# A change to a kernel

A Trainium2 kernel in raw Bass. Each change is traced through the code before it is run; then its result is given, and at the end why.

## The inputs

From the reference program:

~~~python
kernel_name = 'mk_gnn_ffn_d2_gnn_r16_6b0e25'
~~~

The reference program's inputs, by name, type and shape:

~~~text
x: float32 [1250, 768]
src: int32 [40000]
dst: int32 [40000]
L0_gnn_W1s: float32 [768, 768]
L0_gnn_b1s: float32 [768]
L0_gnn_W1d: float32 [768, 768]
L0_gnn_b1d: float32 [768]
L0_gnn_attn1: float32 [8, 96]
L0_gnn_ln1_w: float32 [768]
L0_gnn_ln1_b: float32 [768]
L0_gnn_Wos: float32 [768, 768]
L0_gnn_bos: float32 [768]
L0_gnn_Wod: float32 [768, 768]
L0_gnn_bod: float32 [768]
L0_gnn_attno: float32 [1, 768]
L0_gnn_lno_w: float32 [768]
L0_gnn_lno_b: float32 [768]
L0_ffn_phi: float32 [768, 32, 32]
L0_ffn_scale: float32 [1]
L0_ffn_w1: float32 [32, 768, 192]
L0_ffn_b1: float32 [32, 192]
L0_ffn_w2: float32 [32, 192, 768]
L0_ffn_b2: float32 [32, 768]
L1_gnn_W1: float32 [768, 768]
L1_gnn_b1: float32 [768]
L1_gnn_W2: float32 [768, 768]
L1_gnn_b2: float32 [768]
L1_ffn_router_w: float32 [768, 8]
L1_ffn_router_b: float32 [8]
L1_ffn_w1: float32 [8, 768, 1152]
L1_ffn_b1: float32 [8, 1152]
L1_ffn_w2: float32 [8, 1152, 768]
L1_ffn_b2: float32 [8, 768]
~~~

## The kernel

This version passes the check below. Parts that the changes do not touch are left out, as marked.

~~~python
from contextlib import ExitStack
import concourse.bass as bass
from concourse import mybir
ALU = mybir.AluOpType
ACT = mybir.ActivationFunctionType
AX = mybir.AxisListType
F32 = mybir.dt.float32
I32 = mybir.dt.int32
U32 = mybir.dt.uint32
FR = mybir.dt.float32r
F16, BF16 = mybir.dt.float16, mybir.dt.bfloat16
U16 = mybir.dt.uint16
P = 128
NODES, D = 1250, 768
NB = -(-NODES // P)
ROWS = NB * P
LAST = NODES - (NB - 1) * P
KD = D // P
EDGES = 40000
WIDE, NARROW = 4, P // 4
WIDE_GROUPS = -(-EDGES // (P * WIDE))
# ... lines 22 to 24 left out
TILES = WIDE_GROUPS * WIDE
TQ = TILES // 4
NEAR = P // 2
NEAR_BLOCKS = -(-NODES // NEAR)
NEAR_VISITS = -(-EDGES // P) + NEAR_BLOCKS - 1
VQ = NEAR_VISITS // 4
PAIR_VISITS = -(-EDGES // (2 * P)) + NB - 1
NONE = -5.0
LENT = NB - 1
HALF = D // 2
NEG = -1.0e30
NO_NODE = 4096
HEADS = 8
BANK = 512
ds = bass.ds
def bcast(ap, axis, n):
    new = ap.unsqueeze(axis)
    shape = list(new.shape)
    shape[axis] = n
    return new.broadcast_to(shape)
class Chain:
    def __init__(self, eng, sem):
        self.eng, self.sem, self.base, self.i, self.per, self.n = eng, sem, 0, None, 0, 0
# ... lines 48 to 60 left out
class Scope(ExitStack):
# ... lines 62 to 69 left out
    def sb(self, name, shape, dt=F32):
        return self.enter_context(self.nc.sbuf_tensor(f"{self.name}_{name}", shape, dt))
    def ps(self, name, shape):
        return self.enter_context(self.nc.psum_tensor(f"{self.name}_{name}", shape, F32))
    def sem(self, name):
        self.sems.append(self.nc.alloc_semaphore(f"{self.name}_{name}"))
        return self.sems[-1]
# ... lines 77 to 81 left out
def blk(t, b):
    return t[:, ds(b, 1), :].squeeze(1)
def layer_norms(nc, dve, chain, H, X, W, weight=None, bias=None, row=None, dealt=False, scale=None, st=None):
    if st is None:
        st = W.st
# ... lines 87 to 91 left out
        last = nc.vector.bn_aggr(W.mv[:, b, :], st[:, b])
# ... lines 93 to 106 left out
        to, at = H[:, b, :], X[:, b, 0:D]
        if dealt:
            to, at = to.rearrange("p (k q) -> p k q", k=KD), at.rearrange("p (q k) -> p k q", k=KD)
        last = nc.vector.tensor_scalar(to, at, W.mv[:, b, 0:1], W.rstd[:, b:b + 1], ALU.subtract, ALU.mult)
# ... lines 111 to 118 left out
        self.st, self.mv = c.sb("st", [P, NB, 2, 6]), c.sb("mv", [P, NB, 2])
# ... lines 120 to 134 left out
def setup(nc, R, x, src, dst):
    EARLY = 3
    LISTS = ((1, 6, NEAR_VISITS), (2, 7, PAIR_VISITS), (WIDE, 5, WIDE_VISITS))
    with Scope(nc, "set") as c:
        rows = c.sb("rows", [TQ, 2, 4, P], I32)
# ... lines 140 to 146 left out
        before = [c.sb(f"before{n}", [TQ, 4, visits], BF16) for n, (_, _, visits) in enumerate(LISTS)]
# ... lines 148 to 155 left out
        turned = c.ps("turned", [P, 2, 4, P])
# ... lines 157 to 159 left out
        psL = c.ps("near_dst", [P, 4, P])
# ... lines 161 to 163 left out
        W = Roots(c)
# ... lines 165 to 167 left out
        s_gi, s_id, s_iota, s_cast, s_v = (c.sem(n) for n in ("gi", "ident", "iota", "cast", "v"))
        s_before, s_units, s_hot, s_lists, s_local = (c.sem(n) for n in ("before", "units", "hot", "listed", "local"))
# ... lines 170 to 325 left out
def project(nc, R, name, weights, table, biases, attn, heads):
    hd, he = D // heads, head_width(heads)
    width = heads * he
    with Scope(nc, name) as c:
        w = [c.sb("w0", [P, KD, D]), R.X[:, 0:KD, :]]
        bias = [c.sb(f"bias{j}", [P, D]) for j in range(2)]
        at = c.sb("attn", [P, D])
        rows = c.sb("rows", [P, D])
        rowsT = [c.sb(f"rowsT{s}", [P, KD, P]) for s in range(2)]
# ... lines 335 to 337 left out
        psT = [c.ps(f"psT{s}", [P, 2, BANK]) for s in range(2)]
        psO = [c.ps(f"psO{j}", [P, 2, BANK]) for j in range(2)]
        s_w, s_b, s_v = [c.sem(f"weights{j}") for j in range(2)], c.sem("biases"), c.sem("v")
        s_rows, s_turn, s_turned, s_mm, s_taken, s_out, s_store = (c.sem(x) for x in ("rows", "turn", "turned", "mm", "taken", "out", "store"))
# ... lines 342 to 382 left out
        def _(dve):
# ... lines 384 to 392 left out
            for r in (high_, low_):
                cols = byhead(r[:].bitcast(F32))
# ... lines 395 to 433 left out
        def _(pe):
            def turn(b, s):
                pe.wait_ge(s_rows, b + 1)
                pe.wait_ge(s_turned, b + 1)
                for k in range(KD):
                    last = nc.tensor.transpose(psT[s][:, k // 3, (k % 3) * P:(k % 3 + 1) * P], rows[:, k * P:(k + 1) * P], R.ident[:])
                last.then_inc(s_turn, 1)
            def multiply(b, s):
                pe.wait_ge(s_turned, b + 3)
                for j in range(2):
                    pe.wait_ge(s_w[j], 16 * KD)
                    for a in range(2):
                        pe.wait_ge(s_taken, b * 4 + j * 2 + a + 1)
                        for k in range(KD):
                            last = nc.tensor.matmul(psO[j][:, a, 0:HALF], rowsT[s][:, k, :], w[j][:, k, a * HALF:(a + 1) * HALF],
                                                    start=(k == 0), stop=(k == KD - 1))
                        last.then_inc(s_mm, 1)
# ... lines 451 to 459 left out
def logits(nc, R, name, fs, attn, heads):
# ... lines 461 to 469 left out
    with Scope(nc, name) as c:
# ... lines 471 to 473 left out
        one = c.sb("one", [P, 1])
# ... lines 475 to 477 left out
        s_at, s_v, s_one, s_z = c.sem("attn"), c.sem("v"), c.sem("one"), c.sem("z")
        s_g = [c.sem(f"g{k}") for k in range(RING)]
        s_d = [c.sem(f"d{s}") for s in range(2)]
        s_away, s_spread, s_mm, s_part, s_sum = (c.sem(x) for x in ("away", "spread", "mm", "part", "sum"))
# ... lines 482 to 529 left out
        def _(dve):
# ... lines 531 to 545 left out
            def reduce(n, j):
                k = j % 4
                for h in range(lone):
                    lo, hi = h * he, (h + 1) * he
# ... lines 550 to 589 left out
            for j in range(4):
                visit(BATCHES * 4 - 4 + j, j, PAIRS, BATCHES - 1)
def edge_softmax(nc, R, name, heads, summed):
    W = P + 2
    with Scope(nc, name) as c:
        S = c.sb("S", [VQ, 4, heads, W])
        pen = c.sb("pen", [VQ, 2, 4, heads, W])
        run = c.sb("run", [VQ, 2, heads, W])
        sides = c.sb("sides", [VQ, 4, 4, heads])
        rowsd = c.sb("rowsd", [heads, 4, NEAR_VISITS])
# ... lines 600 to 611 stand in the diff
            turn = R.turn
            strip, s_strip, s_eye = c.sb("strip", [P, 2 * ROWS - P], F16), c.sem("strip"), c.sem("eye")
        block = c.enter_context(nc.Block())
        if not summed:
            @block.sync
            def _(sp):
                sp.wait_ge(s_strip, 2)
                for b in range(NB):
                    sp.dma_start(R.eye[b * P:(b + 1) * P, :], strip[:, (NB - 1 - b) * P:(NB - 1 - b) * P + ROWS]).then_inc(s_eye, 16)
                sp.wait_ge(s_eye, 16 * NB)
        @block.tensor
        def _(pe):
# ... lines 624 to 630 stand in the diff
            for j in range(4):
                for q in range(4):
                    last = nc.tensor.transpose(psR[:, j, q * VQ:(q + 1) * VQ], sides[:, q, j, :], R.ident[0:VQ, 0:VQ])
            last.then_inc(s_rows, 1)
            pe.wait_ge(s_carry, 1)
            for j in range(2):
# ... lines 637 to 665 stand in the diff
                nc.gpsimd.iota(numbers[:], [[1, TILES]], 0, 0, allow_small_or_imprecise_dtypes=True).then_inc(s_numbers, 1)
                pool.wait_ge(s_blank, 1)
                for b in range(NB):
                    nc.gpsimd.tensor_copy(R.counts[:, b, b * P:(b + 1) * P], R.ident[:]).then_inc(s_empty, 1)
            else:
# ... lines 671 to 676 stand in the diff
            flat = "p h w -> p (h w)"
            def scans():
# ... lines 679 to 693 stand in the diff
                nc.vector.tensor_copy(pen[:, 0, q, :, 2:P + 1], bcast(same, 1, heads))
                chain(nc.vector.tensor_copy(pen[:, 1, q, :, 1:P], bcast(same, 1, heads)))
            nc.vector.memset(pen[:, 0, :, :, 0:1], NEG)
            chain(nc.vector.memset(pen[:, 1, :, :, P + 1:W], NEG))
            nc.vector.memset(S[:, :, :, 0:1], NEG)
# ... lines 699 to 715 stand in the diff
                nc.vector.tensor_copy(sides[:, q, 0, :], run[:, 0, :, P:P + 1].squeeze(2))
                chain(nc.vector.tensor_copy(sides[:, q, 1, :], run[:, 1, :, 1:2].squeeze(2)))
            dve.sem_inc(s_side, 1)
            if summed:
                nc.vector.memset(R.counts[:], 0).then_inc(s_blank, 1)
            dve.wait_ge(s_rows, 1)
            chain(nc.vector.tensor_copy(rowsd[:], psR[:, :, 0:NEAR_VISITS]))
            last, first, dfirst, dlast = (rowsd[:, j, :] for j in range(4))
            whole, cont, nocont = a[:, 0, :], a[:, 1, :], a[:, 2, :]
            T1 = NEAR_VISITS - 1
# ... lines 726 to 734 left out
            chain(nc.vector.tensor_tensor_scan(seen[:, 1, ::-1], a[:, 4, ::-1], first[:, ::-1], NEG, ALU.add, ALU.max))
            nc.vector.memset(carry[:, 0, 0:1], NEG)
            chain(nc.vector.memset(carry[:, 1, T1:NEAR_VISITS], NEG))
            nc.vector.tensor_tensor(carry[:, 0, 1:NEAR_VISITS], seen[:, 0, 0:T1], a[:, 2, 0:T1], ALU.add)
            chain(nc.vector.tensor_tensor(carry[:, 1, 0:T1], seen[:, 1, 1:NEAR_VISITS], a[:, 2, 0:T1], ALU.add))
            dve.sem_inc(s_carry, 1)
            dve.wait_ge(s_back, 1)
            back = psC[0:VQ, 0:8 * heads].rearrange("p (j q h) -> p j q h", j=2, q=4)
            nc.vector.tensor_copy(S[:, :, :, 0:1], back[:, 0].unsqueeze(3))
            chain(nc.vector.tensor_copy(S[:, :, :, P + 1:W], back[:, 1].unsqueeze(3)))
# ... lines 745 to 752 stand in the diff
    cuts = [(0, width // 2), (width // 2, cols)]
    he = width // heads
    RING, DEEP = 8, 4
    LOOPS = PAIR_VISITS // DEEP
    TAIL = PAIR_VISITS - LOOPS * DEEP
    with Scope(nc, name) as c:
        g = c.sb("g", [P, RING, cols])
        sel = c.sb("sel", [P, DEEP, 2, P], FR)
        psO = [c.ps(f"psO{s}", [P, 2, BANK]) for s in range(DEEP)]
        s_v, s_zero = c.sem("v"), c.sem("zero")
        s_g = [c.sem(f"g{j}") for j in range(RING)]
        s_w = [c.sem(f"w{k}") for k in range(2)]
        s_mm, s_sel, s_add = c.sem("mm"), c.sem("sel"), c.sem("add")
# ... lines 766 to 776 left out
        def _(dve):
# ... lines 778 to 783 left out
            def make(v, j, i):
                dve.wait_ge(s_mm, v * 2 + 2)
                nc.vector.tensor_tensor(sel[:, j], bcast(R.nodes[:, 0:P], 1, 2), bcast(R.pair_dst[:, ds(v * 2, 2)], 2, P), ALU.is_equal).then_inc(s_sel, 1)
                rows = g[:, j * 2, 0:width].rearrange("p (h e) -> p h e", h=heads)
                dve.wait_ge(s_g[j * 2], i * 16 + 16)
                nc.vector.tensor_tensor(rows, rows, R.L[:, :, ds(v * 2, 1)].broadcast_to([P, heads, he]), ALU.mult).then_inc(s_w[0], 1)
            def add(v, j):
# ... lines 791 to 793 left out
                for a, (lo, hi) in enumerate(cuts):
                    acc = R.acc[:, ds(b, 1), lo:hi].squeeze(1)
                    nc.vector.tensor_tensor(acc, acc, psO[j][:, a, 0:hi - lo], ALU.add).then_inc(s_add, 1)
# ... lines 797 to 805 left out
            dve.wait_ge(s_add, PAIR_VISITS * 2 + 8)
        @block.scalar
        def _(act):
            def weigh(v, j, i):
# ... lines 810 to 813 left out
                last.then_inc(s_w[1], 1)
# ... lines 815 to 834 left out
def edge_sums(nc, R, name, table, rows, x, room):
    UP = 2.0 ** 15
    DEEP = 4
    BATCH = NB // 2
    fetches, by_scalar = (2, 1, 2, 2), (1, 1, 1, 0)
    SCALAR = sum(by_scalar)
    with Scope(nc, name) as c:
        nodes, one = c.sb("nodes", [P, ROWS], F16), c.sb("one", [P, 1])
# ... lines 843 to 849 left out
        psC = [c.ps(f"psC{j}", [P, 2, BANK]) for j in range(DEEP)]
        s_v, s_nodes, s_cast, s_minus, s_away, s_eq, s_sel, s_pick, s_mm = (
            c.sem(n) for n in ("v", "nodes", "cast", "minus", "away", "eq", "sel", "pick", "mm"))
        s_part, s_add, s_rows, s_x = c.sem("part"), c.sem("add"), c.sem("rows"), c.sem("x")
# ... lines 854 to 948 left out
        def _(pe):
            def multiply(i, j):
                v, n = i * DEEP + j, fetches[j]
                pe.wait_ge(s_add, v + 1)
                pe.wait_ge(s_sel, v + 1)
                if by_scalar[j]:
                    pe.wait_ge(s_pick, i * SCALAR + j + 2)
                pe.wait_ge(s_fetched[j], (i + 1) * 16 * n)
                for b in range(NB):
                    to = psC[j][:, b // BATCH, b % BATCH * 3 * NARROW:(b % BATCH + 1) * 3 * NARROW]
                    for k in range(WIDE):
                        own = pick[j][:, k, b * P:(b + 1) * P] if k < WIDE - n else fetched[j][:, k - WIDE + n, b * P:(b + 1) * P]
                        last = nc.tensor.matmul(to, own, sel[:, j, k].rearrange("p k q -> p (k q)"), start=(k == 0), stop=(k == WIDE - 1))
                last.then_inc(s_mm, 1)
# ... lines 963 to 967 left out
def finish_project(nc, R, name, heads, acc, weight, bias, weights, table, biases, attn):
# ... lines 969 to 971 left out
    with Scope(nc, name) as c:
        W = Roots(c)
# ... lines 974 to 977 left out
        plus, at, rows = [R.X[:, KD + j, :] for j in range(2)], R.X[:, KD + 2, :], c.sb("rows", [P, D])
        rowsT = [c.sb(f"rowsT{s}", [P, KD, P]) for s in range(2)]
# ... lines 980 to 982 left out
        psT = [c.ps(f"psT{s}", [P, 2, BANK]) for s in range(2)]
        psO = [c.ps(f"psO{j}", [P, 2, BANK]) for j in range(2)]
        s_ln, s_w, s_b, s_v = c.sem("norm"), [c.sem(f"weights{j}") for j in range(2)], c.sem("biases"), c.sem("v")
        s_low, s_exp, s_side, s_done, s_val, s_root, s_normed = (c.sem(x) for x in ("low", "exp", "side", "done", "variance", "rooted", "normed"))
        s_rows, s_turn, s_turned, s_mm, s_taken, s_out, s_store = (c.sem(x) for x in ("rows", "turn", "turned", "mm", "taken", "out", "store"))
# ... lines 988 to 1015 left out
        def _(act):
# ... lines 1017 to 1031 left out
            def turned(b):
                act.wait_ge(s_turn, b + 1)
                if b >= 2:
                    act.wait_ge(s_mm, (b - 1) * 4)
                nc.scalar.copy(rowsT[b % 2][:].rearrange("p (a k) q -> p a (k q)", a=2), psT[b % 2][:, :, 0:HALF]).then_inc(s_turned, 1)
# ... lines 1037 to 1052 left out
        def _(dve):
# ... lines 1054 to 1057 left out
            for r in (high, low):
                cols = r[:].bitcast(F32)
# ... lines 1060 to 1142 left out
            def turn(b):
                pe.wait_ge(s_rows, b + 1)
                if b >= 2:
                    pe.wait_ge(s_turned, b - 1)
                for k in range(KD):
                    last = nc.tensor.transpose(psT[b % 2][:, k // 3, (k % 3) * P:(k % 3 + 1) * P], rows[:, k * P:(k + 1) * P], R.ident[:])
                last.then_inc(s_turn, 1)
            def multiply(b, j):
                pe.wait_ge(s_turned, b + 1)
                if b == 0:
                    pe.wait_ge(s_w[j], 16 * KD)
                for a in range(2):
                    if b:
                        pe.wait_ge(s_taken, (b - 1) * 4 + j * 2 + a + 1)
                    for k in range(KD):
                        last = nc.tensor.matmul(psO[j][:, a, 0:HALF], rowsT[b % 2][:, k, :], w[j][:, k, a * HALF:(a + 1) * HALF], start=(k == 0), stop=(k == KD - 1))
                    last.then_inc(s_mm, 1)
# ... lines 1160 to 1165 left out
EXPERTS, SLOTS, HID = 32, 32, 192
# ... lines 1167 to 1176 left out
        st, mv, mv1 = c.sb("st", [P, NB, 2, 6]), c.sb("mv", [P, NB, 2]), c.sb("mv1", [P, NB, 2])
        val, root, rstd, part = (c.sb(x, [P, NB]) for x in ("val", "root", "rstd", "part"))
        ones = c.sb("ones", [P, P])
        rowsT = [c.sb(f"rowsT{s}", [P, KD, P]) for s in range(2)]
        gm, rm, gs = c.sb("gm", [P, 2, EXPERTS, 1]), c.sb("rm", [P, 2]), c.sb("gs", [P, 2, EXPERTS, 1])
        psM = [c.ps(f"psM{s}", [P, 2, BANK]) for s in range(2)]
        psT = c.ps("psT", [P, 2, BANK])
        psL = c.ps("psL", [P, 2, BANK])
        logits_of = [psM[0] if b in (5, 7, 9) else psL for b in range(NB)]
        turned_of = [psM[1] if b in (6, 8) else psT for b in range(NB)]
        s_load, s_store, s_plus, s_const, s_v = (c.sem(x) for x in ("load", "store", "plus", "const", "v"))
        s_mix, s_den, s_side, s_taken, s_elu, s_sum, s_used = (c.sem(x) for x in ("mix", "den", "side", "taken", "elu", "sum", "used"))
        s_val, s_root, s_sq, s_norm, s_nval, s_nroot, s_inv, s_ph = (c.sem(x) for x in ("val", "root", "sq", "norm", "nval", "nroot", "inv", "ph"))
        s_rows, s_turn, s_turned, s_mm, s_sub, s_exp = (c.sem(x) for x in ("rows", "turn", "turned", "mm", "sub", "exp"))
        s_phi = c.sem("phi")
        inverse, spare = squares
        flat = "p a e -> p (a e)"
# ... lines 1194 to 1229 left out
            def turned(b):
                act.wait_ge(s_turn, b + 1)
                if b >= 2:
                    act.wait_ge(s_mm, b - 1)
                nc.scalar.copy(rowsT[b % 2][:].rearrange("p (a k) q -> p a (k q)", a=2), turned_of[b][:, :, 0:HALF]).then_inc(s_turned, 1)
# ... lines 1235 to 1363 left out
            def turn(b):
                pe.wait_ge(s_rows, b + 1)
                before = [j for j in range(b) if turned_of[j] is turned_of[b]]
                if before:
                    pe.wait_ge(s_turned, before[-1] + 1)
                if turned_of[b] is psM[1]:
                    pe.wait_ge(s_taken, NB)
                for k in range(KD):
                    last = nc.tensor.transpose(turned_of[b][:, k // 3, (k % 3) * P:(k % 3 + 1) * P], normed[b][:, k * P:(k + 1) * P], R.ident[:])
                last.then_inc(s_turn, 1)
            def multiply(b):
                pe.wait_ge(s_turned, b + 1)
                if b == 0:
                    pe.wait_ge(s_ph, KD)
                if logits_of[b] is psM[0]:
                    pe.wait_ge(s_taken, NB - 1)
                before = [j for j in range(b) if logits_of[j] is logits_of[b]]
                if before:
                    pe.wait_ge(s_exp, before[-1] * 2 + 1)
                for a in range(2):
                    for k in range(KD):
                        last = nc.tensor.matmul(logits_of[b][:, a, :], rowsT[b % 2][:, k, :], ph[:, k, a * BANK:(a + 1) * BANK], start=(k == 0), stop=(k == KD - 1))
                last.then_inc(s_mm, 1)
# ... lines 1387 to 1409 left out
        ps = [c.ps(f"ps{j}", [P, BANK]) for j in range(4)]
        s_mm, s_copy = c.sem("mm"), c.sem("copy")
# ... lines 1412 to 1431 left out
def soft_experts(nc, R, name, hidden_weights, b1, w2, b2, slotsT, eo, room, h, comb):
    G, SHARED = EXPERTS // 4, P // 2
    with Scope(nc, name) as c:
# ... lines 1435 to 1440 left out
        psT = c.ps("psT", [P, 3, P])
        psE = [c.ps(f"psE{s}", [P, 2, BANK]) for s in range(2)]
        s_w2, s_b1, s_b2 = [c.sem(f"w2{s}") for s in range(2)], c.sem("b1"), c.sem("b2")
        s_h, s_biased, s_gelu, s_turn, s_turned, s_e, s_out, s_zero = (c.sem(x) for x in ("h", "biased", "gelu", "turn", "turned", "e", "out", "zero"))
# ... lines 1445 to 1458 left out
        def _(act):
# ... lines 1460 to 1468 left out
            for g in range(G):
# ... lines 1470 to 1476 left out
                for odd in range(2):
                    half = slice(odd * SHARED, (odd + 1) * SHARED)
                    for rows, m, n in ((slice(0, P), 0, odd), (half, 1, 2)):
                        to, at = (t.rearrange("p (a b q) -> p a b q", a=2, b=2)[:, :, odd, :] for t in (hT[rows, m, :], psT[rows, n, :]))
# ... lines 1481 to 1555 left out
        s_mm, s_add, s_stats = (c.sem(x) for x in ("mm", "add", "stats"))
# ... lines 1557 to 1587 left out
def norm_counted(nc, R, name, st):
    with Scope(nc, name) as c:
        W = Roots(c)
        s_v, s_row = c.sem("v"), c.sem("row")
# ... lines 1592 to 1601 left out
def gcn_layers(nc, R, name, layers):
    GROUPS = ((0, 7), (7, 9), (9, 10))
    CHUNKS = ((0, 4), (4, 7), (7, 10))
    STRIP = slice(P - 32, P)
    MANY = 2048.0
    with Scope(nc, name) as c:
# ... lines 1608 to 1612 left out
        bias = [room[:, (NB + KD) * D:(NB + KD) * D + HALF], c.sb("bias", [P, HALF])[:]]
# ... lines 1614 to 1620 left out
        s_v, s_ones, s_const, s_count, s_low, s_many, s_rank, s_take, s_excess = (
            c.sem(x) for x in ("v", "ones", "const", "count", "low", "many", "rank", "take", "excess"))
        s_took, s_copied_rows, s_filled, s_mix, s_turned, s_mm, s_taken, s_out, s_high = (
            c.sem(x) for x in ("took", "copied_rows", "filled", "mix", "turned", "mm", "taken", "out", "high"))
        mv, val, root, rstd, sq = c.sb("mv", [P, NB, 2]), many, place, total, upto
        s_w, s_b, s_x = c.sem("weights"), c.sem("bias"), c.sem("x")
# ... lines 1627 to 1762 left out
        def _(pe):
# ... lines 1764 to 1780 left out
            def rank():
# ... lines 1782 to 1784 left out
                nc.tensor.matmul(psO[:, 1, 0:NB], ones, many[:], start=True, stop=True).then_inc(s_rank, 1)
            def first_mixes(n):
                lo, hi = CHUNKS[0]
# ... lines 1788 to 1810 left out
                for k in range(KD):
                    mix(k, NB - 1, R.high, lo, hi)
                    mix(k, NB - 1, R.low, lo, hi, stop=True).then_inc(s_mix, 1)
            def mixes(m):
                lo, hi = CHUNKS[m]
# ... lines 1816 to 1820 left out
            def multiply(n, m):
                lo, hi = CHUNKS[m]
                for b in range(lo, hi):
                    for a in range(2):
                        before = (n * NB + b) * 2 + a - 1
                        if before > 0:
                            pe.wait_ge(s_taken, before)
                        for k in range(KD):
                            if b == lo and a == 0:
                                pe.wait_ge(s_turned, (n * 3 + m) * KD + k + 1)
                            last = nc.tensor.matmul(psO[:, a, 0:HALF], sumT[:, k, (b - lo) * P:(b - lo + 1) * P], w[:, k, a * HALF:(a + 1) * HALF],
                                                    start=(k == 0), stop=(k == KD - 1))
                        last.then_inc(s_mm, 1)
            for n in range(2):
                first_mixes(n)
                pe.wait_ge(s_w, 16 * (n + 1))
# ... lines 1837 to 1840 left out
ME, MHID, TOP = 8, 1152, 2
MB = (TOP * NODES - ME) // P + ME
MSLOTS = MB * P
KH = MHID // P
PAIRED = NB * TOP
class ExpertWeights:
    def __init__(self, c, w1, w2):
        self.w1, self.w2 = w1, w2
        self.first = [c.sb(f"w1{s}", [P, KD, MHID]) for s in range(2)]
        self.second = [c.sb(f"w2{s}", [P, KH, D]) for s in range(2)]
        self.s_first, self.s_second = ([c.sem(f"{x}{s}") for s in range(2)] for x in ("w1", "w2"))
        self.biases, self.s_biases = c.sb("b1r", [ME, MHID]), c.sem("b1")
    def load_first(self, sp, s, e, **how):
        sp.dma_start(self.first[s][:], self.w1[ds(e, 1)].squeeze(0).rearrange("(k p) h -> p k h", p=P), **how).then_inc(self.s_first[s], 16)
    def load_second(self, sp, s, e, **how):
# ... lines 1856 to 1864 stand in the diff
        eight, rown, valid = c.sb("eight", [P, ME]), c.sb("rown", [P, NB]), c.sb("valid", [P, NB])
        tri, ones = c.sb("tri", [P, P]), c.sb("ones", [P, P])
        hot, member = c.sb("hot", [P, NB, TOP, ME]), c.sb("member", [P, NB, ME])
        total, upto, going = (c.sb(x, [P, ME, NB]) for x in ("total", "upto", "going"))
        blocks, blocksi = c.sb("blocks", [P, ME]), c.sb("blocksi", [P, ME], I32)
        start = c.sb("start", [P, ME + 1])
        place, placed = c.sb("place", [P, NB, ME]), c.sb("placed", [P, NB, TOP, ME])
        slotf = c.sb("slotf", [P, NB, TOP, 1])
        gate = c.sb("gate", [P, NB, TOP])
        slot, slot_block, slot_row = (c.sb(x, [P, PAIRED], I32) for x in ("slot", "slot_block", "slot_row"))
        block_of, row_of = c.sb("block_of", [P, PAIRED]), c.sb("row_of", [P, PAIRED])
        in_block = c.sb("in_block", [P, 3, PAIRED, MB])
        in_row = weights.second[1][:].rearrange("p k d -> p (k d)")[:, 0:PAIRED * P].rearrange("p (n q) -> p n q", n=PAIRED)
# ... lines 1878 to 1895 stand in the diff
            sp.dma_start(weights.biases[:], b1).then_inc(weights.s_biases, 16)
            sp.wait_ge(s_listed, 1)
            e = sp.value_load(R.block_expert[0:1, 0:1], min_val=0, max_val=ME - 1)
            weights.load_first(sp, 0, e)
            weights.load_second(sp, 0, e)
            sp.wait_ge(s_st, 48)
        @block.gpsimd
        def _(pool):
            lax = dict(allow_small_or_imprecise_dtypes=True)
            nc.gpsimd.iota(eight[:], [[1, ME]], 0, 0, **lax).then_inc(s_c, 1)
            nc.gpsimd.iota(rown[:], [[P, NB]], 0, 1, **lax).then_inc(s_c, 1)
            nc.gpsimd.iota(mb[:], [[1, MB]], 0, 0, **lax).then_inc(s_c, 1)
            nc.gpsimd.memset(ones[:], 1.0).then_inc(s_c, 1)
            pool.wait_ge(s_c, 4)
# ... lines 1910 to 1948 stand in the diff
            chain(nc.vector.reciprocal(red[:], red[:]))
            chain(nc.vector.tensor_tensor(pr[:], pr[:], red[:].broadcast_to([P, NB, ME]), ALU.mult))
            for b in range(NB):
                last = nc.vector.max(best[:, b, :], pr[:, b, :])
            chain(last)
            for b in range(NB):
                last = nc.vector.max_index(which[:, b, :], best[:, b, :], pr[:, b, :])
            chain(last)
            nc.vector.tensor_copy(gate[:], best[:, :, 0:TOP])
            chain(nc.vector.tensor_copy(whichf[:], which[:, :, 0:TOP]))
            dve.wait_ge(s_c, 5)
# ... lines 1960 to 1965 left out
            dve.sem_inc(s_member, 1)
# ... lines 1967 to 1969 left out
            dve.wait_ge(s_rank, 1)
            chain(nc.vector.tensor_copy(total[:], psC[:, 1].rearrange("p b e -> p e b")))
            flat = "p e b -> p (e b)"
# ... lines 1973 to 2002 left out
            chain(nc.vector.tensor_scalar(rown[:], rown[:], -float(ROWS - 1), None, ALU.add))
            nc.vector.tensor_tensor(in_block[:, 1], in_block[:, 2], bcast(gate[:].rearrange("p b k -> p (b k)"), 2, MB), ALU.mult)
            for k in range(TOP):
                last = nc.vector.tensor_tensor(in_block[:, 0].rearrange("p (b k) j -> p b k j", k=TOP)[:, :, k], in_block[:, 2].rearrange("p (b k) j -> p b k j", k=TOP)[:, :, k],
                                               bcast(rown[:], 2, MB), ALU.mult)
            for n in range(0, PAIRED, PAIRED // 4):
                part = slice(n, n + PAIRED // 4)
                nc.vector.tensor_tensor(in_row[:, part], bcast(R.nodes[:, 0:P], 1, PAIRED // 4), bcast(row_of[:, part], 2, P), ALU.is_equal).then_inc(s_hot, 1)
            dve.wait_ge(s_placed, 1)
            nc.vector.tensor_scalar(R.slots[:, :, 0], psS[:, 0], float(ROWS - 1), None, ALU.add)
# ... lines 2013 to 2040 stand in the diff
            nc.tensor.matmul(psC[:, 1].rearrange("p b e -> p (b e)"), ones[:], m, start=True, stop=True).then_inc(s_rank, 1)
            for n in range(PAIRED):
                if n % (PAIRED // 4) == 0:
                    pe.wait_ge(s_hot, n // (PAIRED // 4) + 1)
                last = nc.tensor.matmul(psS[:], in_row[:, n, :], in_block[:, 0:2, n, :], start=(n == 0), stop=(n == PAIRED - 1))
            last.then_inc(s_placed, 1)
def experts(nc, R, name, rows_table, weights, b2, out):
    with Scope(nc, name) as c:
        w1t, w2t, s_w1, s_w2 = weights.first, weights.second, weights.s_first, weights.s_second
        b1r, b1t = weights.biases, c.sb("b1t", [P, KH, ME])
        rows = [R.H[:, s, :] for s in range(2)]
        y = [R.H[:, 2 + s, :] for s in range(2)]
        b2t = [R.H[:, 4 + s, :] for s in range(2)]
        rowsT = [c.sb(f"rowsT{s}", [P, KD, P]) for s in range(2)]
        hT = [c.sb(f"hT{s}", [P, KH, P]) for s in range(2)]
        psT = c.ps("psT", [P, 2, BANK])
        psH = [c.ps(f"psH{j}", [P, BANK]) for j in range(4)]
        psY = c.ps("psY", [P, 2, BANK])
        s_b, s_bt, s_bc, s_turn, s_turned, s_h, s_gelu, s_y, s_add = (c.sem(x) for x in ("b", "bt", "bc", "turn", "turned", "h", "gelu", "y", "add"))
        s_b2, s_rows = ([c.sem(f"{x}{s}") for s in range(2)] for x in ("b2", "rows"))
# ... lines 2061 to 2064 left out
        def blocks(eng, one, last=None):
# ... lines 2066 to 2089 left out
        def _(pool):
            def gather(j):
                pool.wait_ge(s_turn, j + 1)
                nc.gpsimd.indirect_dma_start(out=rows[j % 2], out_offset=None, in_=rows_table,
                                             in_offset=bass.IndirectOffsetOnAxis(ap=R.slots[:, j, 0:1], axis=0)).then_inc(s_rows[j % 2], 16)
# ... lines 2095 to 2105 left out
            pool.wait_ge(s_put, 16 * MB)
        @block.scalar
        def _(act):
            act.wait_ge(s_bt, 1)
            nc.scalar.copy(b1t[:], psY[:, 0, 0:KH * ME].rearrange("p (k e) -> p k e", e=ME)).then_inc(s_b, 1)
            act.wait_ge(s_b, 1)
            def gelus(i, s):
# ... lines 2113 to 2115 left out
                for m in range(KH):
                    act.wait_ge(s_h, (j + 2) * KH + m + 1)
                    nc.scalar.activation(hT[s][:, m, :], psH[m % 4][:, 0:P], ACT.Gelu, bias=b1t[:, m, ds(e, 1)]).then_inc(s_gelu, 1)
            blocks(act, gelus)
        @block.vector
        def _(dve):
# ... lines 2122 to 2126 left out
            def turned(j, s):
                dve.wait_ge(s_turn, j + 3)
                nc.vector.tensor_copy(rowsT[s][:].rearrange("p (a k) q -> p a (k q)", a=2), psT[:, :, 0:HALF]).then_inc(s_turned, 1)
# ... lines 2130 to 2144 left out
        def _(pe):
# ... lines 2146 to 2150 left out
            def turn(j, s):
                pe.wait_ge(s_rows[s], (j - s) * 8 + 16)
                for k in range(KD):
                    last = nc.tensor.transpose(psT[:, k // 3, (k % 3) * P:(k % 3 + 1) * P], rows[s][:, k * P:(k + 1) * P], R.ident[:])
                last.then_inc(s_turn, 1)
            def one(i, s, last_one=False):
# ... lines 2157 to 2177 left out
def program(nc, A, out):
    with ExitStack() as ctx:
        def sb(name, shape, dt=F32):
            return ctx.enter_context(nc.sbuf_tensor(name, shape, dt))
        class R:
            pass
        R.ident = sb("ident", [P, P])
        R.nodes = sb("nodes", [P, P])
        R.X = sb("X", [P, NB, D])
        h_at = -(-nc.sbuf_base // 32) * 32
        R.H = sb("H", [P, NB, D])
        sb("wider", [P, 8 * NB])
        R.dinv = sb("dinv", [P, NB])
        R.st = sb("st", [P, NB, 2, 6])
        R.eye = nc.dram_tensor("eye", (ROWS, ROWS), F16, kind="Internal").ap()
        stored = nc.dram_tensor("stored", (P, NB, ROWS), U16, kind="Internal").ap()
        R.near_rows = nc.dram_tensor("near_rows", (NEAR_VISITS, P), BF16, kind="Internal").ap()
        def table(name, width, rows=ROWS):
            return nc.dram_tensor(name, (rows, width), F32, kind="Internal").ap()
        soft = ctx.enter_context(ExitStack())
        with ExitStack() as gat:
            def keep(name, shape, dt=F32):
                return gat.enter_context(nc.sbuf_tensor(name, shape, dt))
# ... lines 2201 to 2212 left out
            R.L = gat.enter_context(nc.sbuf_tensor("L", [P, HEADS, NEAR_VISITS], F32))
            layers = ((1, HEADS, "W1s", "W1d", "b1s", "b1d", "attn1", "ln1_w", "ln1_b"),
                      (2, 1, "Wos", "Wod", "bos", "bod", "attno", "lno_w", "lno_b"))
            for n, heads, ws, wd, bs, bd, at, lw, lb in layers:
# ... lines 2217 to 2220 left out
                if n == 1:
                    with nc.sbuf_tensor("fd1", [P, NEAR_BLOCKS, width], FR) as R.fd:
# ... lines 2223 to 2225 left out
                    first = fs, width, heads, lw, lb
                    continue
                with nc.sbuf_tensor("fd2", [P, NEAR_BLOCKS * width + 16], FR) as fd:
                    R.fd = fd[:, 0:NEAR_BLOCKS * width].rearrange("p (n e) -> p n e", e=width)
                    before, cols, many, lw, lb = first
# ... lines 2231 to 2238 left out
            rows = nc.alloc_sbuf_tensor_at("rows", [P, NB, width], F32, offset=h_at)
            R.sums = soft.enter_context(nc.sbuf_tensor("summed", [P, NB, ROWS], F32, side="right"))
# ... lines 2241 to 2243 left out
        with soft:
            sums = soft.enter_context(nc.sbuf_tensor("sums", [P, NB], F32))
            room = soft.enter_context(nc.sbuf_tensor("room2", [P, NB * SE], F32, side="right"))
# ... lines 2247 to 2265 left out
        with ExitStack() as gcn:
            R.room = gcn.enter_context(nc.sbuf_tensor("room", [P, NB * ROWS], F32, side="right"))
# ... lines 2268 to 2272 left out
        R.slots = sb("slots", [P, MB, 2], I32)
        R.block_expert = sb("block_expert", [1, MB], I32)
        R.block_fresh = sb("block_fresh", [1, MB], I32)
        rows_table = table("moe_rows", D)
        with Scope(nc, "ew") as c:
            weights = ExpertWeights(c, A["L1_ffn_w1"], A["L1_ffn_w2"])
# ... lines 2279 to 2299 left out
~~~

## The check

Each version is built for the chip and then run in the instruction-level simulator with its race detector on. The run must end, and the outputs must be finite and agree with the reference within bounds. A version can fail by a data race, a semaphore race, a deadlock, NaN or inf, wrong values, a read of memory that it has not written, or a refusal by the build. The simulator fills memory that was never written with NaN and refuses most reads of bytes that still belong to an earlier tile.

## Change 1, to the kernel above

~~~diff
--- before.py
+++ after.py
@@ -600,12 +600,12 @@
         a = c.sb("a", [heads, 6, NEAR_VISITS])
         seen = c.sb("seen", [heads, 2, NEAR_VISITS])
         carry = c.sb("carry", [heads, 2, NEAR_VISITS])
-        lost = c.sb("lost", [VQ, 4, P])
-        banks = c.ps("banks", [P, 8, BANK])
-        psR, psC = banks[0:heads, 4:8, :], banks[:, 0, :]
-        s_v, s_turn, s_side, s_rows, s_carry, s_back = (c.sem(x) for x in ("v", "turn", "side", "rows", "carry", "back"))
+        psS = c.ps("psS", [P, 2, 4, P])
+        psR = c.ps("psR", [heads, 4, BANK])
+        psC = c.ps("psC", [P, BANK])
+        s_v, s_turn, s_copied, s_side, s_rows, s_carry, s_back = (c.sem(x) for x in ("v", "turn", "copied", "side", "rows", "carry", "back"))
         s_exp, s_exped, s_ret, s_retd = c.sem("exp"), c.sem("exped"), c.sem("ret"), c.sem("retd")
-        s_empty, s_blank, s_numbers, s_turns = c.sem("empty"), c.sem("blank"), c.sem("numbers"), c.sem("turns")
+        s_masked, s_empty, s_blank, s_numbers, s_turns = c.sem("masked"), c.sem("empty"), c.sem("blank"), c.sem("numbers"), c.sem("turns")
         if summed:
             numbers, turn = c.sb("numbers", [P, TILES]), c.sb("turn", [VQ, 4, TILES])
         else:
@@ -624,7 +624,9 @@
             for q in range(4):
                 for h in range(heads):
                     n = q * heads + h
-                    t = nc.tensor.transpose(banks[0:VQ, n // 4, n % 4 * P:(n % 4 + 1) * P], R.L[:, h, q * VQ:(q + 1) * VQ], R.ident[:])
+                    if n >= 8 and n % 4 == 0:
+                        pe.wait_ge(s_copied, n // 4 - 1)
+                    t = nc.tensor.transpose(psS[0:VQ, n // 4 % 2, n % 4, :], R.L[:, h, q * VQ:(q + 1) * VQ], R.ident[:])
                     if n % 4 == 3:
                         t.then_inc(s_turn, 1)
             pe.wait_ge(s_side, 1)
@@ -637,29 +639,38 @@
                 for q in range(4):
                     last = nc.tensor.transpose(psC[0:VQ, (j * 4 + q) * heads:(j * 4 + q + 1) * heads], carry[:, j, q * VQ:(q + 1) * VQ], R.ident[0:heads, 0:heads])
             last.then_inc(s_back, 1)
-            for q in range(4):
-                if summed:
-                    lo, hi = 0, TILES
-                    pe.wait_ge(s_turns, q + 1)
-                else:
-                    lo, hi = (0, 2 * PAIR_VISITS) if q == 0 else (max(0, q * VQ - NEAR_BLOCKS), min(2 * PAIR_VISITS, q * VQ + VQ + 2 * NB))
-                pe.wait_ge(s_exped, q + 1)
-                for h in range(heads):
-                    t = nc.tensor.matmul(banks[:, h, lo:hi], S[:, q, h, 1:P + 1], turn[:, q, lo:hi], start=(q == 0), stop=(q == 3), skip_group_check=True)
-                    if q == 3:
-                        t.then_inc(s_ret, 1)
+            for h in range(heads):
+                if h == 0:
+                    pe.wait_ge(s_masked, 4)
+                if h >= 2:
+                    pe.wait_ge(s_retd, h - 1)
+                back = psS[:, h % 2, :, :].rearrange("p a b -> p (a b)")
+                for q in range(4):
+                    if summed:
+                        lo, hi = 0, TILES
+                        pe.wait_ge(s_turns, q + 1)
+                    else:
+                        lo, hi = (0, 2 * PAIR_VISITS) if q == 0 else (max(0, q * VQ - NEAR_BLOCKS), min(2 * PAIR_VISITS, q * VQ + VQ + 2 * NB))
+                    last = nc.tensor.matmul(back[:, lo:hi], S[:, q, h, 1:P + 1], turn[:, q, lo:hi], start=(q == 0), stop=(q == 3), skip_group_check=True)
+                last.then_inc(s_ret, 1)
         @block.scalar
         def _(act):
+            for n in range(heads):
+                act.wait_ge(s_turn, n + 1)
+                for k in range(4):
+                    m = n * 4 + k
+                    last = nc.scalar.copy(S[:, m // heads, m % heads, 1:P + 1], psS[0:VQ, n % 2, k, :])
+                last.then_inc(s_copied, 1)
             if summed:
                 for b in range(NB):
                     nc.scalar.activation(R.sums[:, b].rearrange("p (c i) -> p c i", c=NB), bcast(R.ident[:], 1, NB), ACT.Copy, scale=0.0).then_inc(s_empty, 1)
             for q in range(4):
                 act.wait_ge(s_exp, q + 1)
-                nc.scalar.activation(S[:, q, :, 1:P + 1], S[:, q, :, 1:P + 1], ACT.Exp, scale=-1.0).then_inc(s_exped, 1)
+                nc.scalar.activation(S[:, q, :, 1:P + 1], S[:, q, :, 1:P + 1], ACT.Exp).then_inc(s_exped, 1)
             for h in range(heads):
                 act.wait_ge(s_ret, h + 1)
                 cols = TILES if summed else NEAR_VISITS
-                nc.scalar.copy(R.L[:, h, 0:cols], banks[:, h, 0:cols]).then_inc(s_retd, 1)
+                nc.scalar.copy(R.L[:, h, 0:cols], psS[:, h % 2, :, :].rearrange("p a b -> p (a b)")[:, 0:cols]).then_inc(s_retd, 1)
         @block.gpsimd
         def _(pool):
             if summed:
@@ -671,6 +682,10 @@
                 nc.gpsimd.memset(strip[:], 0.0).then_inc(s_strip, 1)
                 pool.wait_ge(s_strip, 1)
                 nc.gpsimd.tensor_copy(strip[:, ROWS - P:ROWS], R.ident[:]).then_inc(s_strip, 1)
+            for q in range(4):
+                pool.wait_ge(s_exped, q + 1)
+                w = S[:, q, :, 1:P + 1]
+                nc.gpsimd.tensor_tensor(w, w, bcast(R.valid[:, q, :], 1, heads), ALU.mult).then_inc(s_masked, 1)
         @block.vector
         def _(dve):
             chain = Chain(dve, s_v)
@@ -679,15 +694,11 @@
                 for q in range(4):
                     yield q
                     chain(nc.vector.tensor_tensor_scan(run[:, 0].rearrange(flat), pen[:, 0, q].rearrange(flat), S[:, q].rearrange(flat), NEG, ALU.add, ALU.max))
-                    chain(nc.vector.tensor_tensor_scan(run[:, 1].rearrange(flat)[:, ::-1], pen[:, 1, q].rearrange(flat)[:, ::-1], run[:, 0].rearrange(flat)[:, ::-1], NEG, ALU.add, ALU.max))
+                    chain(nc.vector.tensor_tensor_scan(run[:, 1].rearrange(flat)[:, ::-1], pen[:, 1, q].rearrange(flat)[:, ::-1], S[:, q].rearrange(flat)[:, ::-1], NEG, ALU.add, ALU.max))
                     yield q
-            nc.vector.memset(pen[:, 0, :, :, 1:2], 0.0)
-            nc.vector.memset(pen[:, 0, :, :, P + 1:W], 0.0)
-            nc.vector.memset(pen[:, 1, :, :, 0:1], 0.0)
-            nc.vector.memset(pen[:, 1, :, :, P:P + 1], 0.0)
-            nc.vector.tensor_scalar(lost[:], R.valid[:], -1.0, -NEG, ALU.add, ALU.mult)
+            chain(nc.vector.memset(pen[:], 0.0))
             for q in range(4):
-                same = run[:, q % 2, 0, 0:P - 1]
+                same = run[:, 0, 0, 0:P - 1]
                 e = R.ends[:, 0, q]
                 chain(nc.vector.tensor_tensor(same, e[:, 2:P + 1], e[:, 1:P], ALU.not_equal))
                 chain(nc.vector.tensor_scalar(same, same, NEG, None, ALU.mult))
@@ -699,17 +710,12 @@
             chain(nc.vector.memset(S[:, :, :, P + 1:W], NEG))
             for q in range(4):
                 nc.vector.tensor_copy(sides[:, q, 2, :], R.ends[:, 0, q, 1:2].broadcast_to([VQ, heads]))
-                nc.vector.tensor_copy(sides[:, q, 3, :], R.ends[:, 0, q, P:P + 1].broadcast_to([VQ, heads]))
+                chain(nc.vector.tensor_copy(sides[:, q, 3, :], R.ends[:, 0, q, P:P + 1].broadcast_to([VQ, heads])))
             if summed:
                 dve.wait_ge(s_numbers, 1)
                 for q in range(4):
                     nc.vector.tensor_scalar(turn[:, q], numbers[0:VQ, :], R.near_tile[:, q:q + 1], None, ALU.is_equal).then_inc(s_turns, 1)
-            for n in range(heads):
-                dve.wait_ge(s_turn, n + 1)
-                to = S[:, n * 4 // heads, n * 4 % heads:n * 4 % heads + 4, 1:P + 1] if heads > 1 else S[:, :, 0, 1:P + 1]
-                less = bcast(lost[:, n * 4 // heads, :], 1, 4) if heads > 1 else lost[:]
-                last = nc.vector.tensor_tensor(to, banks[0:VQ, n, :].rearrange("p (a b) -> p a b", a=4), less, ALU.add)
-            chain(last)
+            dve.wait_ge(s_copied, heads)
             it = scans()
             for q in it:
                 next(it)
@@ -745,8 +751,8 @@
             it = scans()
             for q in it:
                 next(it)
-                w = S[:, q, :, 1:P + 1]
-                chain(nc.vector.scalar_tensor_tensor(out=w, in0=run[:, 1, :, 1:P + 1], scalar=NEG / 8, in1=w, op0=ALU.max, op1=ALU.subtract))
+                chain(nc.vector.tensor_tensor(run[:, 0], run[:, 0], run[:, 1], ALU.max))
+                chain(nc.vector.tensor_tensor(S[:, q, :, 1:P + 1], S[:, q, :, 1:P + 1], run[:, 0, :, 1:P + 1], ALU.subtract))
                 dve.sem_inc(s_exp, 1)
 def aggregate(nc, R, name, table, width, heads):
     cols = width + 1
@@ -1856,9 +1862,9 @@
         sp.dma_start(self.second[s][:], self.w2[ds(e, 1)].squeeze(0).rearrange("(k p) d -> p k d", p=P), **how).then_inc(self.s_second[s], 16)
 def route(nc, R, name, wr, br, rows_table, out, weights, b1):
     with Scope(nc, name) as c:
-        w, bias, one = c.sb("w", [P, KD, ME]), c.sb("bias", [1, ME]), c.sb("one", [1, P])
-        rows = [c.sb(f"rows{s}", [P, D]) for s in range(2)]
-        rowsT = [c.sb(f"rowsT{s}", [P, KD, P]) for s in range(2)]
+        w, bias = c.sb("w", [P, KD, ME]), c.sb("bias", [ME, 1])
+        restT, lg = c.sb("restT", [P, KD, ROWS - 2 * BANK]), c.sb("lg", [ME, ROWS])
+        cols = [weights.first[1][:, :, 0:BANK], weights.first[1][:, :, BANK:2 * BANK], restT[:]]
         pr, best = c.sb("probs", [P, NB, ME]), c.sb("best", [P, NB, ME])
         which, whichf = c.sb("which", [P, NB, ME], U32), c.sb("whichf", [P, NB, TOP])
         red = c.sb("red", [P, NB, 1])
@@ -1878,18 +1884,19 @@
         mb, ends, exf = c.sb("mb", [P, MB]), c.sb("ends", [1, MB, ME]), c.sb("exf", [1, MB])
         fresh = c.sb("fresh", [1, MB])
         psT = [c.ps(f"psT{s}", [P, 2, BANK]) for s in range(2)]
-        psL = [c.ps(f"psL{s}", [P, BANK]) for s in range(2)]
+        psL = [c.ps(f"psL{s}", [ME, BANK]) for s in range(2)]
+        psB = c.ps("psB", [P, NB, ME])
         psC = c.ps("psC", [P, 2, NB, ME])
         psS = c.ps("psS", [P, 2, MB])
-        s_w, s_v, s_c, s_rows, s_turn, s_turned, s_mm = (c.sem(x) for x in ("weights", "v", "consts", "rows", "turn", "turned", "mm"))
+        s_w, s_v, s_c, s_turn, s_turned, s_mm = (c.sem(x) for x in ("weights", "v", "consts", "turn", "turned", "mm"))
         s_listed = c.sem("listed")
-        s_logit, s_sub, s_exp, s_member, s_rank, s_hot, s_st, s_placed = (
-            c.sem(x) for x in ("logit", "sub", "exp", "member", "rank", "hot", "st", "placed"))
+        s_logit, s_back, s_sub, s_exp, s_member, s_rank, s_hot, s_st, s_placed = (
+            c.sem(x) for x in ("logit", "back", "sub", "exp", "member", "rank", "hot", "st", "placed"))
         block = c.enter_context(nc.Block())
         @block.sync
         def _(sp):
             sp.dma_start(w[:], wr.rearrange("(k p) e -> p k e", p=P)).then_inc(s_w, 16)
-            sp.dma_start(bias[:], br.rearrange("(o e) -> o e", o=1)).then_inc(s_w, 16)
+            sp.dma_start(bias[:], br.rearrange("(e o) -> e o", o=1)).then_inc(s_w, 16)
             sp.dma_start(rows_table.rearrange("(b p) d -> p b d", p=P), R.H[:]).then_inc(s_st, 16)
             sp.dma_start(out[0:(NB - 1) * P, :].rearrange("(b p) d -> p b d", p=P), R.X[:, 0:NB - 1, :]).then_inc(s_st, 16)
             sp.dma_start(out[(NB - 1) * P:NODES, :], R.X[0:LAST, NB - 1, :]).then_inc(s_st, 16)
@@ -1910,39 +1917,31 @@
             nc.gpsimd.affine_select(out=tri[:], in_=ones[:], compare_op=ALU.is_gt, fill=0.0, base=0, pattern=[[1, P]], channel_multiplier=-1).then_inc(s_c, 1)
         @block.scalar
         def _(act):
-            act.sem_inc(s_turn, 2)
-            with act.Fori(0, NB // 2) as i:
-                for s in range(2):
-                    b = i * 2 + s
-                    act.wait_ge(s_turn, b + 1)
-                    nc.scalar.copy(rows[s][:], blk(R.H, b)).then_inc(s_rows, 1)
             act.wait_ge(s_sub, 1)
             nc.scalar.activation(pr[:], pr[:], ACT.Exp).then_inc(s_exp, 1)
         @block.vector
         def _(dve):
             chain = Chain(dve, s_v)
-            dve.sem_inc(s_mm, 2)
-            chain(nc.vector.memset(one[:], 1.0))
-            dve.sem_inc(s_logit, 2)
-            def turned(b, s):
-                dve.wait_ge(s_turn, b + 3)
-                dve.wait_ge(s_mm, b + 1)
-                nc.vector.tensor_copy(rowsT[s][:].rearrange("p (a k) q -> p a (k q)", a=2), psT[s][:, :, 0:HALF]).then_inc(s_turned, 1)
-            def logit(b, s):
-                dve.wait_ge(s_mm, b + 3)
-                nc.vector.tensor_copy(blk(pr, b), psL[s][:, 0:ME]).then_inc(s_logit, 1)
-            turned(0, 0)
-            with dve.Fori(0, NB // 2 - 1) as i:
-                turned(i * 2 + 1, 1)
-                logit(i * 2, 0)
-                turned(i * 2 + 2, 0)
-                logit(i * 2 + 1, 1)
-            turned(NB - 1, 1)
-            logit(NB - 2, 0)
-            logit(NB - 1, 1)
-            dve.wait_ge(s_logit, NB + 2)
-            chain(nc.vector.tensor_reduce(red[:], pr[:], AX.X, ALU.max))
-            chain(nc.vector.tensor_tensor(pr[:], pr[:], red[:].broadcast_to([P, NB, ME]), ALU.subtract))
+            def turned(b):
+                dve.wait_ge(s_turn, b + 1)
+                to = cols[b // 4][:, :, b % 4 * P:(b % 4 + 1) * P]
+                nc.vector.tensor_copy(to, psT[b % 2][:, :, 0:HALF].rearrange("p a (k q) -> p (a k) q", q=P)).then_inc(s_turned, 1)
+            def logit(g):
+                lo, hi = g * BANK, min((g + 1) * BANK, ROWS)
+                dve.wait_ge(s_mm, g + 1)
+                if g == 0:
+                    dve.wait_ge(s_w, 32)
+                nc.vector.tensor_scalar(lg[:, lo:hi], psL[g % 2][:, 0:hi - lo], bias[:, 0:1], None, ALU.add).then_inc(s_logit, 1)
+            for b in range(7):
+                turned(b)
+            logit(0)
+            for b in range(7, NB):
+                turned(b)
+            logit(1)
+            logit(2)
+            dve.wait_ge(s_back, 1)
+            chain(nc.vector.tensor_reduce(red[:], psB[:], AX.X, ALU.max))
+            chain(nc.vector.tensor_tensor(pr[:], psB[:], red[:].broadcast_to([P, NB, ME]), ALU.subtract))
             dve.sem_inc(s_sub, 1)
             dve.wait_ge(s_exp, 1)
             chain(nc.vector.tensor_reduce(red[:], pr[:], AX.X, ALU.add))
@@ -2013,28 +2012,37 @@
             nc.vector.tensor_copy(R.slots[:, :, 1].bitcast(F32), psS[:, 1])
         @block.tensor
         def _(pe):
-            pe.wait_ge(s_w, 32)
-            pe.wait_ge(s_v, 1)
-            def turn(b, s):
-                pe.wait_ge(s_rows, b + 1)
+            def turn(b):
+                if b >= 2:
+                    pe.wait_ge(s_turned, b - 1)
                 for k in range(KD):
-                    last = nc.tensor.transpose(psT[s][:, k // 3, (k % 3) * P:(k % 3 + 1) * P], rows[s][:, k * P:(k + 1) * P], R.ident[:])
+                    last = nc.tensor.transpose(psT[b % 2][:, k // 3, (k % 3) * P:(k % 3 + 1) * P], R.H[:, b, k * P:(k + 1) * P], R.ident[:])
                 last.then_inc(s_turn, 1)
-            def multiply(b, s):
-                pe.wait_ge(s_turned, b + 1)
-                pe.wait_ge(s_logit, b + 1)
+            def multiply(g):
+                lo, hi = g * BANK, min((g + 1) * BANK, ROWS)
+                pe.wait_ge(s_turned, hi // P)
+                if g == 0:
+                    pe.wait_ge(s_w, 32)
+                if g >= 2:
+                    pe.wait_ge(s_logit, g - 1)
                 for k in range(KD):
-                    nc.tensor.matmul(psL[s][:, 0:ME], rowsT[s][:, k, :], w[:, k, :], start=(k == 0), stop=False)
-                nc.tensor.matmul(psL[s][:, 0:ME], one[:], bias[:], start=False, stop=True).then_inc(s_mm, 1)
-            turn(0, 0)
-            with pe.Fori(0, NB // 2 - 1) as i:
-                turn(i * 2 + 1, 1)
-                multiply(i * 2, 0)
-                turn(i * 2 + 2, 0)
-                multiply(i * 2 + 1, 1)
-            turn(NB - 1, 1)
-            multiply(NB - 2, 0)
-            multiply(NB - 1, 1)
+                    last = nc.tensor.matmul(psL[g % 2][:, 0:hi - lo], w[:, k, :], cols[g][:, k, 0:hi - lo], start=(k == 0), stop=(k == KD - 1))
+                last.then_inc(s_mm, 1)
+            def back(lo, hi):
+                pe.wait_ge(s_logit, lo // 4 + 1)
+                for b in range(lo, hi):
+                    last = nc.tensor.transpose(psB[:, b, :], lg[:, b * P:(b + 1) * P], R.ident[0:ME, 0:ME])
+                return last
+            for b in range(6):
+                turn(b)
+            multiply(0)
+            for b in range(6, NB):
+                turn(b)
+            multiply(1)
+            multiply(2)
+            back(0, 4)
+            back(4, 8)
+            back(8, NB).then_inc(s_back, 1)
             pe.wait_ge(s_member, 1)
             m = member[:].rearrange("p b e -> p (b e)")
             nc.tensor.matmul(psC[:, 0].rearrange("p b e -> p (b e)"), tri[:], m, start=True, stop=True)
~~~

### Trace

1. Diff by hunk.
 - edge_softmax buffers: `lost` and `banks` go; `psS` [P,2,4,P] (2 banks), `psR` (4), `psC` (1), `s_copied` and `s_masked` come.
 - PE: transposes alternate between two banks; the return matmuls run per head on bank `h % 2`.
 - ACT: copies `psS` to `S`; Exp loses `scale=-1.0`; the copy back reads `psS`.
 - GpSimd: multiplies `S` by `R.valid`.
 - DVE: `pen` is zeroed whole, `same` is one buffer, the backward scan reads `S`, and the maximum is joined afterwards.
 - route buffers: `bias` [ME,1], `restT`, `lg`, `cols` inside `weights.first[1]`; `rows`, `rowsT` and `one` go; `psB` comes and `psL` becomes [ME,BANK].
 - route engines: ACT loses its copies; DVE and PE get unrolled `turned`, `logit`, `turn`, `multiply` and `back`.

2. Does a transpose overwrite a bank that ACT still reads? With heads=8, group g = n//4 writes bank g%2. At n=8, `pe.wait_ge(s_copied, n // 4 - 1)` asks for 1, so group 0 is copied. At n=16 it asks for 3 (group 2 copied), and at n=28 for 6 (group 5). ACT waits `s_turn` n+1 before copying group n. With heads=1 there is one group and no wait. The index `m // heads, m % heads` inverts n = q*heads+h. Closed.

3. Are the `S` reads ordered? DVE waits `s_copied` for heads, and its edge memsets touch columns 0 and P+1 only, beside ACT's 1:P+1. Later the path is DVE `s_exp`, ACT `s_exped`, GpSimd `s_masked`, PE `pe.wait_ge(s_masked, 4)`. GpSimd on q and DVE on q+1 touch disjoint slices. GpSimd reads SBUF only. This chain also orders the first return matmul after ACT's first-phase reads of `psS`.

4. Return banks: h=2 waits `s_retd` 1 (head 0 copied) and h=7 waits 6 (head 5 copied). ACT reads one bank while PE fills the other. At q=0 the start matmul covers TILES=316 or 2*PAIR_VISITS=332 columns, equal to NEAR_VISITS=332, so later slices accumulate on written columns. `start` clears one bank per head, and heads do not interleave in a bank. Closed.

5. Is the softmax value kept? `run[:,0]` is a prefix maximum and `run[:,1]` a suffix maximum; their maximum is the segment maximum, carries included. `pen` is zero where not set, and NEG at column 0 forward and P+1 backward. The sides at P and 1 still hold end-segment maxima. Unmasked lanes may raise a maximum, but a common shift cancels, each exponent is at most zero, and `R.valid` zeroes invalid weights. The second of the two readers of `same` is itself the chained instruction, so its next write follows. No fault shows.

6. Does `chain(tensor_tensor(run[:, 0], ...))` meet the next scan? The subtraction is chained before the next scan begins. Closed by those two calls.

7. Route handshakes. PE runs turns 0 to 5, multiply(0), turns 6 to 9, multiply(1), multiply(2), back. turn(2) waits `s_turned` 1 and turn(9) waits 8. multiply(0) waits 4, multiply(1) 8, multiply(2) 10 with `s_logit` 1. DVE runs turned 0 to 6, logit(0), turned 7 to 9, logits 1 and 2. turned(6) needs `s_turn` 7, which follows multiply(0), and of DVE that needs only `s_turned` 4. The backs wait `s_logit` 1, 2 and 3. No cycle.

8. Do `cols` bytes collide? SP loads slot 0 only in the printed route, and `in_row` lies in `second[1]`. `first[1]` has 1152 columns, enough for 1024; `restT` holds the last 256. SBUF: `restT` 6144 and `lg` 5120 replace about 12800 bytes. `bias` [8,1] is guarded by `s_w` 32 on DVE and `w` by the same count on PE.

9. PSUM in route: `psT` 4 banks, `psL` 2, then `psB` 320 bytes, `psC` 640 and `psS` with MB=27, 216. Packed by bytes the last three share one bank, 1176 of 2048; one bank each would make nine against eight. The printed lines do not say how the allocator rounds. If they share, is there a conflict? DVE reads `psB` before `s_member`, the printed `psC` read follows `s_rank`, and `psS` is written only after `s_hot` and read after `s_placed`. The Trainium skill's PSUM page makes same-bank access by two engines an error, but these printed accesses are apart in time. The space remains a risk.

10. Is the new DVE operand expressible? The line is `psT[b % 2][:, :, 0:HALF].rearrange("p a (k q) -> p (a k) q", q=P)`. `psT` is [P,2,512]; the slice leaves step 512, count 2 for a. Splitting 384 gives k step 128, count 3, and q step 1, count 128. Merging (a k) needs a's step to be 3*128 = 384, but it is 512. The starts wanted are 0, 128, 256, 512, 640, 768: the gap from 256 to 512 is double. One [step, count] pair cannot name them.

11. Could another line make that view legal? The removed copy put the split on the contiguous destination, `"p (a k) q -> p a (k q)"`, leaving the PSUM side as [P,2,384]. The other printed merges, such as `"p h w -> p (h w)"` and `psS[:, h % 2, :, :]` to 512 columns, are contiguous. The new destination [P,6,128], with row step 1152 or 256, is an ordinary three-dimensional view; only the PSUM merge is irregular. If the view stayed four-dimensional its shape would be [P,2,3,128] against [P,6,128]. A uniform step of 128 would instead read columns 384 to 511, which no transpose wrote.

12. Weighing: softmax banks, handshakes and values close, and route's waits close. The irregular merge of step 10 is met while instructions are constructed, before any run, with the nine-bank count as a second build-time risk. The forecast is a refusal by the build, with real doubt, because the operand's acceptance turns on how the view is formed.

Verdict before the run: the build refuses it (chance of passing: 42 in 100).

### Result

The version was refused by the build.

~~~text
AssertionError: ran out of PSUM while allocating tensor r1_psS (dt.float32[128, 2, 27])
  line 2305, in kernel: program(nc, args, out)
  line 2287, in program: route(nc, R, "r1", A["L1_ffn_router_w"], A["L1_ffn_router_b"], rows_table, out, weights, A["L1_ffn_b1"])
  line 1890, in route: psS = c.ps("psS", [P, 2, MB])
  line 73, in ps: return self.enter_context(self.nc.psum_tensor(f"{self.name}_{name}", shape, F32))
~~~

## Trying a fix

Step 9 found this: `r1_psS`, `float32[128, 2, 27]`, holds only 216 bytes per partition, yet the allocator rounds each tensor up to a bank. `psT` takes four, `psL` two, `psB`, `psC` and `psS` one each: nine against eight. The new `psB` can share a bank; `psC`'s has room.

~~~diff
--- before.py
+++ after.py
@@ -1886,6 +1886,6 @@
         psT = [c.ps(f"psT{s}", [P, 2, BANK]) for s in range(2)]
         psL = [c.ps(f"psL{s}", [ME, BANK]) for s in range(2)]
-        psB = c.ps("psB", [P, NB, ME])
-        psC = c.ps("psC", [P, 2, NB, ME])
+        psC = c.ps("psC", [P, 3, NB, ME])
+        psB = psC[:, 2]
         psS = c.ps("psS", [P, 2, MB])
         s_w, s_v, s_c, s_turn, s_turned, s_mm = (c.sem(x) for x in ("weights", "v", "consts", "turn", "turned", "mm"))
~~~

`psC` becomes 240 floats, 960 bytes of one 2048-byte bank, so the total is eight banks. The slices 0 and 1 keep their places. DVE finishes reading `psB` before `s_member`, which PE awaits before it writes `psC`, so the shared bank brings no overlap. The risk left is the merge `"p a (k q) -> p (a k) q"` of step 10, which the allocation stop hid and which may be refused. Chance of passing: 60 in 100.

The patched version was refused by the build.

~~~text
ValueError: Grouped output dimensions ["a", "k"] are not adjacent in the input
  line 2287, in program: route(nc, R, "r1", A["L1_ffn_router_w"], A["L1_ffn_router_b"], rows_table, out, weights, A["L1_ffn_b1"])
  line 1922, in route: @block.vector
  line 1936, in _: turned(b)
  line 1928, in turned: nc.vector.tensor_copy(to, psT[b % 2][:, :, 0:HALF].rearrange("p a (k q) -> p (a k) q", q=P)).then_inc(s_turned, 1)
~~~

### A second try, on top of the first

The first fault is gone: PSUM now fits, and the operand fault that it hid shows. The message refuses the grouping of `a` and `k` in `turned`. `psT[b % 2][:, :, 0:HALF]` steps 512 elements in `a`, while `k` steps 128 three times and so ends at 384. Six blocks start at 0, 128, 256, 512, 640 and 768, which no single step names. The change moved this merge from the destination to PSUM. With `psT[b % 2][:, :, 0:HALF]` as the operand, a repair has to keep `a` and `k` apart on the PSUM side. The destination's `(a k)` axis of six has one even step, 1152 in `weights.first[1]` or 256 in `restT`, so it splits into two by three; its columns cannot be merged, so the old form of the copy does not fit it. No other printed merge crosses such a gap.

~~~diff
--- before.py
+++ after.py
@@ -1926,5 +1926,5 @@
                 dve.wait_ge(s_turn, b + 1)
                 to = cols[b // 4][:, :, b % 4 * P:(b % 4 + 1) * P]
-                nc.vector.tensor_copy(to, psT[b % 2][:, :, 0:HALF].rearrange("p a (k q) -> p (a k) q", q=P)).then_inc(s_turned, 1)
+                nc.vector.tensor_copy(to.rearrange("p (a k) q -> p a k q", a=2), psT[b % 2][:, :, 0:HALF].rearrange("p a (k q) -> p a k q", q=P)).then_inc(s_turned, 1)
             def logit(g):
                 lo, hi = g * BANK, min((g + 1) * BANK, ROWS)
~~~

Both operands become [P, 2, 3, P] by splits alone, and block `a * 3 + k` matches the transpose's place `k // 3`, `k % 3`. One instruction still raises `s_turned` once, so every wait keeps its count. The new risk is an operand with three free dimensions, which the printed copy into `S[:, :, :, 0:1]` also has in form. Route's later stages have not run yet, so a fault in values or ordering may still show. Chance of passing: 82 in 100.

The patched version passed the check.

The run confirms that eight banks suffice in `route` and that the split operands build, with values and ordering passing the check; the patched version was not run on a chip. The patch cures both refusals, adds no wait and gives up no part of the change. One phrase is false: the change "moved this merge from the destination to PSUM". The old destination merged `k` with `q`; merging `a` with `k` is new.

## Why change 1 failed

PSUM is counted in whole banks here: the Trainium skill's PSUM page gives 8 per partition, and the runs bear out that a small tensor takes one whole. Before the change `route` had 4 + 2 banks plus `psC` and `psS`, exactly 8, with none to spare.

The second rule is that a group in a view may join two dimensions only if one step covers both: here the outer step, 512, would have to equal the inner step times its count, 3*128 = 384. Before the change the PSUM operand was the plain slice `psT[s][:, :, 0:HALF]`, and the grouping `(k q)` stood on the contiguous `rowsT`.

`psB` and `psC` now share a bank, where the skill makes access by two engines at once an error. `s_back` holds DVE until the transposes are done, `s_member` holds PE until DVE has read `psB`, and `s_rank` guards the printed `psC` read.

On a chip. The build refuses this version, so no program exists and nothing reaches a chip.

The trace in hindsight. The refusal was forecast, but mainly by the other of its two causes. Step 12 says the irregular merge "is met while instructions are constructed", "with the nine-bank count as a second build-time risk". The true order is the reverse: the `c.ps` calls run before the engine blocks, and the build stopped there.

Step 9 held the cause of the first message, "nine against eight", but left it open because "The printed lines do not say how the allocator rounds".

Step 10 was right too: once the banks fitted, the builder refused that merge. The patched version keeps `p a k q` on both sides; step 11 weighed that four-dimensional view for the PSUM side alone.

To carry over. When a change adds a small PSUM tensor to a scope, count all the PSUM tensors live there in whole banks against 8 and not in bytes, and weigh that before any operand, since the allocations here are built first.
